# A change to a kernel

A Trainium2 kernel in Tile for eight cores. Each change is traced through the code before it is run; then its result is given, and at the end why.

## The inputs

From the reference program:

~~~python
kernel_name = 'mk_metaformer_d2_conv_nhwc256_r4_7118b2'
~~~

The reference program's inputs, by name, type and shape, before any split over the cores:

~~~text
x: bfloat16 [8, 56, 56, 64]
L0_conv_qkv_w: bfloat16 [192, 64]
L0_conv_qkv_b: bfloat16 [192]
L0_conv_lepe_w: bfloat16 [64, 1, 3, 3]
L0_conv_lepe_b: bfloat16 [64]
L0_conv_out_w: bfloat16 [64, 64]
L0_conv_out_b: bfloat16 [64]
L0_ffn_router_w: bfloat16 [8, 64]
L0_ffn_w1: bfloat16 [8, 64, 64]
L0_ffn_b1: bfloat16 [8, 64]
L0_ffn_w2: bfloat16 [8, 64, 64]
L0_ffn_b2: bfloat16 [8, 64]
L1_conv_kernel: bfloat16 [3, 3, 64, 64]
L1_ffn_gate_w: bfloat16 [64, 8]
L1_ffn_gate_b: bfloat16 [8]
L1_ffn_W1: bfloat16 [8, 64, 128]
L1_ffn_b1: bfloat16 [8, 128]
L1_ffn_W2: bfloat16 [8, 128, 64]
L1_ffn_b2: bfloat16 [8, 64]
~~~

## The kernel

This version passes the check below.

~~~python
import numpy as np
from contextlib import ExitStack
from concourse import mybir
import concourse.bass as bass
F32 = mybir.dt.float32
BF = mybir.dt.bfloat16
F16 = mybir.dt.float16
U32 = mybir.dt.uint32
ALU = mybir.AluOpType
AF = mybir.ActivationFunctionType
AX = mybir.AxisListType
P, T, C = 112, 28, 64
NR = 49
HP = 58
GT = 448
def input_shard_spec():
    return {"x": (("core_a", "core_b", "hbm"), None, None, None)}
def _consts():
    ident = np.eye(128, dtype=np.float16)
    hm = np.zeros((64, 4), np.float32)
    ee = np.zeros((64, 4, 128), np.float32)
    pool = np.zeros((P, 7), np.float16)
    for h in range(8):
        hm[h * 8:(h + 1) * 8, h % 4] = 0.125
        ee[h * 8:(h + 1) * 8, h // 2, (h % 2) * 64:(h % 2) * 64 + 64] = 1.0
    for p in range(P):
        pool[p, (p % 56) // 8] = 1.0
    sel = np.zeros((128, 12, 128), np.float16)
    for u in range(4):
        sel[2 * u, u, :64] = 1.0
        sel[2 * u + 1, u, 64:] = 1.0
    for u in range(8):
        sel[u, 4 + u, :] = 1.0
    cen = (np.eye(64) - np.ones((64, 64)) / 64).astype(np.float16)
    return ident, hm, ee, cen, pool, sel
def kernel(tc, ins, outs):
    nc = tc.nc
    out = outs[0]
    V, S, G, PE, SP = nc.vector, nc.scalar, nc.gpsimd, nc.tensor, nc.sync
    ident_n, hm_n, ee_n, cen_n, pool_n, sel_n = _consts()
    c_ident = nc.inline_tensor(ident_n, name="c_ident")
    c_hm = nc.inline_tensor(hm_n, name="c_hm")
    c_ee = nc.inline_tensor(ee_n, name="c_ee")
    c_pool = nc.inline_tensor(pool_n, name="c_pool")
    c_sel = nc.inline_tensor(sel_n, name="c_sel")
    c_cen = nc.inline_tensor(cen_n, name="c_cen")
    NOSYNC = mybir.DependencyInfo(mybir.DependencyClass.NoSync, mybir.DependencyReason.DATA)
    def after(a, b):
        tc.add_manual_dep(a.ins, b.ins.name, NOSYNC, reason="order")
    with ExitStack() as st:
        cp = st.enter_context(tc.sbuf_pool(name="cp", bufs=1))
        def load(shape, dt, src, name, eng=SP):
            t = cp.tile(shape, dt, name=name)
            eng.dma_start(out=t[:], in_=src)
            return t
        x = cp.tile([P, T, C], BF, name="x_bf")
        xsrc = ins["x"][:, :, :, :].flatten().rearrange("(t p c) -> p t c", p=P, t=T)
        for g in range(4):
            (SP, S)[g % 2].dma_start(out=x[:, g * 7:g * 7 + 7, :], in_=xsrc[:, g * 7:g * 7 + 7, :])
        wqkv = load([64, 3, 64], BF, ins["L0_conv_qkv_w"][:, :].rearrange("(w o) c -> o w c", o=64), "wqkv")
        ident = load([128, 128], F16, c_ident[:, :], "ident", S)
        wqT_b = cp.tile([65, 3, 64], BF, name="wqT_b")
        SP.dma_start(out=wqT_b[64:65, :, :], in_=ins["L0_conv_qkv_b"][:].rearrange("(o w c) -> o w c", o=1, w=3))
        poolm = load([P, 7], F16, c_pool[:, :], "poolm")
        hm = load([64, 4], F32, c_hm[:, :], "hm")
        bq = load([64, 2], BF, ins["L0_conv_qkv_b"][0:128].rearrange("(w o) -> o w", o=64), "bq")
        ee32 = load([64, 4, 128], F32, c_ee[:, :, :], "ee32")
        wo = load([64, 64], BF, ins["L0_conv_out_w"][:, :], "wo")
        lw = load([64, 9], BF, ins["L0_conv_lepe_w"][:, :, :, :].rearrange("c a h w -> c (a h w)"), "lw")
        lb = load([64, 1], BF, ins["L0_conv_lepe_b"][:].rearrange("(c o) -> c o", o=1), "lb")
        ob = load([64, 1], BF, ins["L0_conv_out_b"][:].rearrange("(c o) -> c o", o=1), "ob")
        cen = load([64, 64], F16, c_cen[:, :], "cen")
        sel = load([128, 12, 128], F16, c_sel[:, :, :], "sel")
        rw = load([8, 64], BF, ins["L0_ffn_router_w"][:, :], "rw")
        w1a = cp.tile([65, 8, 64], BF, name="w1a")
        SP.dma_start(out=w1a[0:64], in_=ins["L0_ffn_w1"][:, :, :].rearrange("e i o -> i e o"))
        SP.dma_start(out=w1a[64:65], in_=ins["L0_ffn_b1"][:, :].rearrange("(a e) o -> a e o", a=1))
        w2a = load([128, 4, 64], BF, ins["L0_ffn_w2"][:, :, :].rearrange("(p two) h d -> (two h) p d", two=2), "w2a")
        b2a = load([8, 64], BF, ins["L0_ffn_b2"][:, :], "b2a")
        kw = load([64, 9, 64], BF, ins["L1_conv_kernel"][:, :, :, :].rearrange("a b i o -> i (a b) o"), "kw")
        gw = cp.tile([65, 8], BF, name="gw")
        SP.dma_start(out=gw[0:64], in_=ins["L1_ffn_gate_w"][:, :])
        SP.dma_start(out=gw[64:65], in_=ins["L1_ffn_gate_b"][:].rearrange("(o e) -> o e", o=1))
        w1b = cp.tile([65, 8, 128], BF, name="w1b")
        SP.dma_start(out=w1b[0:64], in_=ins["L1_ffn_W1"][:, :, :].rearrange("e i o -> i e o"))
        SP.dma_start(out=w1b[64:65], in_=ins["L1_ffn_b1"][:, :].rearrange("(a e) o -> a e o", a=1))
        w2b = load([128, 8, 64], BF, ins["L1_ffn_W2"][:, :, :].rearrange("e h d -> h e d"), "w2b")
        b2b = load([8, 64], BF, ins["L1_ffn_b2"][:, :], "b2b")
        def h16(src, shape, name, eng=G):
            t = cp.tile(shape, F16, name=name)
            eng.tensor_copy(t[:], src[:])
            return t
        mhalf = cp.tile([128, T], F32, name="mhalf")
        G.memset(mhalf[:], -0.5)
        phalf = cp.tile([64, 2], F32, name="phalf")
        G.memset(phalf[:], 0.5)
        wqkv_h = h16(wqkv, [64, 3, 64], "wqkv_h", V)
        wqT = cp.tile([65, 3, 64], F16, name="wqT")
        wqTf = cp.tile([65, 2, 64], F32, name="wqTf")
        bdiag = cp.tile([128, 4, 128], BF, name="bdiag")
        nb3 = cp.tile([128, 4], F32, name="nb3")
        vT = cp.tile([128, HP * HP], F16, name="vT")
        V.memset(vT[64:128], 0.0)
        vTs = vT[:].rearrange("c (h w) -> c h w", w=HP)
        zT = cp.tile([128, HP * HP], F16, name="zT")
        V.memset(zT[64:128], 0.0)
        zTs = zT[:].rearrange("c (h w) -> c h w", w=HP)
        kT = cp.tile([64, NR * 64], F16, name="kT")
        qm = cp.tile([64, NR, 4, 64], F16, name="qm")
        va = cp.tile([64, NR, 4, 17], F16, name="va")
        idx = cp.tile([NR, 8], U32, name="idx")
        xR = cp.tile([65, NR, 64], F16, name="xR")
        V.memset(xR[64:65], 1.0)
        V.memset(va[:, :, :, 16:17], 1.0)
        def rstd_(var, eps, pool, n):
            rs = pool.tile([P, n], F32, name="rs")
            G.tensor_scalar(rs[:], var, 1.0 / C, eps, ALU.mult, ALU.add)
            G.tensor_tensor(out=rs[:], in0=rs[:], in1=mhalf[0:P, 0:n], op=ALU.pow)
            return rs
        with tc.psum_pool(name="ps1", bufs=1) as ps, tc.sbuf_pool(name="lnp", bufs=1) as lnp:
            def ptw(shape, dt=F16):
                return ps.tile(shape, dt, name="ptw", bufs=2)
            def pqt(shape, dt=F32):
                return ps.tile(shape, dt, name="pq", bufs=3)
            pxr = ps.tile([64, NR], F32, name="pxr")
            xn = lnp.tile([P, T, C], F16, name="xn")
            xr = lnp.tile([65, NR], F32, name="xr")
            G.memset(xr[64:65, :], 64.0)
            def ln1(g):
                sl = slice(g * 7, g * 7 + 7)
                sm = lnp.tile([P, 7], F32, name="sm", bufs=2)
                xc = lnp.tile([P, 7, C], F32, name="xc", bufs=2)
                sq = lnp.tile([P, 7, C], F32, name="sq", bufs=2)
                vr = lnp.tile([P, 7], F32, name="vr", bufs=2)
                V.tensor_reduce(sm[:], x[:, sl, :], AX.X, ALU.add)
                V.tensor_scalar(sm[:], sm[:], 1.0 / C, None, ALU.mult)
                V.tensor_tensor(out=xc[:], in0=x[:, sl, :], in1=sm[:].unsqueeze(2).broadcast_to([P, 7, C]), op=ALU.subtract)
                S.activation(sq[:], xc[:], AF.Square)
                V.tensor_reduce(vr[:], sq[:], AX.X, ALU.add)
                rs = rstd_(vr[:], 1e-6, lnp, 7)
                V.tensor_tensor(out=xn[:, sl, :], in0=xc[:], in1=rs[:].unsqueeze(2).broadcast_to([P, 7, C]), op=ALU.mult)
            for g in range(4):
                ln1(g)
                if g == 0:
                    for w in range(3):
                        pt = ptw([64, 64])
                        PE.transpose(pt[:], wqkv_h[:, w, :], ident[0:64, 0:64])
                        S.copy(wqT[0:64, w, :], pt[:])
                    V.tensor_copy(wqT[64:65], wqT_b[64:65])
                    V.tensor_copy(wqTf[:], wqT[:, 0:2, :])
                if g == 1:
                    wsq = lnp.tile([64, 2, 64], F32, name="wsq")
                    V.tensor_tensor(out=wsq[:], in0=wqkv[:, 0:2, :], in1=wqkv[:, 0:2, :], op=ALU.mult)
                    qx = lnp.tile([64, 2], F32, name="qx")
                    V.tensor_reduce(qx[:], wsq[:], AX.X, ALU.add)
                    G.tensor_tensor(out=qx[:], in0=qx[:], in1=phalf[:], op=ALU.pow)
                    bn = lnp.tile([64, 2], F32, name="bn")
                    V.tensor_scalar(bn[:], bq[:], -1.0, None, ALU.mult)
                    V.tensor_tensor(out=bn[:], in0=bn[:], in1=bq[:], op=ALU.max)
                    V.tensor_scalar(qx[:], qx[:], 8.05, None, ALU.mult)
                    V.tensor_tensor(out=qx[:], in0=qx[:], in1=bn[:], op=ALU.add)
                    qp = lnp.tile([64, 1], F32, name="qp")
                    V.tensor_tensor(out=qp[:], in0=qx[:, 0:1], in1=qx[:, 1:2], op=ALU.mult)
                    V.tensor_scalar(qp[:], qp[:], 0.2525, 1e-6, ALU.mult, ALU.add)
                    pB = ptw([128, 4], F32)
                    for p in range(4):
                        PE.matmul(pB[:, p:p + 1], ee32[:, p, :], qp[:])
                    bb = lnp.tile([128, 4], BF, name="bb")
                    V.tensor_copy(bb[:], pB[:])
                    V.tensor_scalar(nb3[:], bb[:], -3.0000015, None, ALU.mult)
                    bbf = lnp.tile([128, 4], F32, name="bbf")
                    V.tensor_copy(bbf[:], bb[:])
                    for p in range(4):
                        V.tensor_scalar(bdiag[:, p, :], ident[:], bbf[:, p:p + 1], None, ALU.mult)
            for t in range(T):
                hr = t // 4
                PE.matmul(pxr[:, hr * 7:hr * 7 + 7], xn[:, t, :], poolm[:], start=(t % 4 == 0), stop=(t % 4 == 3))
            V.tensor_copy(xr[0:64], pxr[:])
            qr = lnp.tile([64, 2, NR], F32, name="qr")
            for w in range(2):
                pr = ptw([64, NR], F32)
                PE.matmul(pr[:], wqTf[:, w, :], xr[:])
                V.tensor_scalar(qr[:, w, :], pr[:], 1.0 / 64, None, ALU.mult)
            pa = ptw([NR, NR], F32)
            PE.matmul(pa[:], qr[:, 0, :], qr[:, 1, :])
            ar = lnp.tile([NR, NR], F32, name="ar")
            V.tensor_copy(ar[:], pa[:])
            am = lnp.tile([NR, 8], F32, name="am")
            V.max(am[:], ar[:])
            V.max_index(idx[:], am[:], ar[:])
            ev = [0]
            def evac(dst, src, sc=None):
                ev[0] += 1
                if ev[0] % 2:
                    S.activation(dst, src, AF.Copy, scale=1.0 if sc is None else sc)
                elif sc is None:
                    V.tensor_copy(dst, src)
                else:
                    V.tensor_scalar(dst, src, sc, None, ALU.mult)
            for hr in range(7):
                rs_ = slice(hr * 7, hr * 7 + 7)
                pt = ps.tile([64, 4, P], F16, name="ptp", bufs=2)
                for j in range(4):
                    PE.transpose(pt[:, j, :], xn[:, hr * 4 + j, :], ident[0:P, 0:P])
                evac(xR[0:64, rs_, :].rearrange("c wr (hp wp) -> c hp wr wp", wp=8),
                     pt[:].rearrange("c t p -> c (t p)").rearrange("c (hp wr wp) -> c hp wr wp", hp=8, wp=8))
                reg = xR[:, rs_, :]
                pq = pqt([64, GT])
                PE.matmul(pq[:], wqT[:, 1, :], reg)
                evac(kT[:, hr * GT:(hr + 1) * GT], pq[:])
                pv = pqt([64, 7, 64])
                for wr in range(7):
                    PE.matmul(pv[:, wr, :], reg[:, wr], wqT[:, 2, :])
                evac(va[:, rs_, :, 0:16], pv[:].rearrange("q r (p c) -> q r p c", c=16))
                if hr == 0:
                    pq = pqt([64, GT])
                    PE.matmul(pq[:], wqT[:, 0, :], reg)
                    for h in range(4):
                        evac(qm[:, rs_, h, :], pq[:].rearrange("c (r q) -> c r q", q=64), hm[:, h:h + 1])
        cwTs = [cp.tile([128, GT], F16, name="cwT%d" % i) for i in range(4)]
        cwn = [0]
        wo_h = cp.tile([64, 64], F16, name="wo_h")
        wo_p = cp.tile([64, 2, 4, 8], F16, name="wo_p")
        rw_h = cp.tile([8, 64], F16, name="rw_h")
        lw_f = cp.tile([64, 9], F32, name="lw_f")
        lb_h = cp.tile([64, 1], F16, name="lb_h")
        identb = cp.tile([128, 128], BF, name="identb")
        woT = cp.tile([64, 64], F16, name="woT")
        woTp = cp.tile([32, 2, 64], F16, name="woTp")
        rwT = cp.tile([64, 8], F16, name="rwT")
        at = cp.tile([128, 9, 64], F16, name="at")
        bcol = cp.tile([64, 1], F32, name="bcol")
        w1a_h = cp.tile([128, 8, 64], F16, name="w1a_h")
        w2a_h = cp.tile([128, 4, 64], F16, name="w2a_h")
        b2a_h = cp.tile([8, 64], F16, name="b2a_h")
        gw_h = cp.tile([65, 8], F16, name="gw_h")
        kb = cp.tile([128, 9, 64], F16, name="kb")
        w1b_h = cp.tile([128, 8, 128], F16, name="w1b_h")
        w2b_h = cp.tile([128, 8, 64], F16, name="w2b_h")
        b2b_h = cp.tile([8, 64], F16, name="b2b_h")
        def setup():
            G.tensor_copy(wo_h[:], wo[:])
            G.tensor_copy(wo_p[:], wo[:].rearrange("o (p two d) -> o two p d", two=2, d=8))
            G.tensor_copy(rw_h[:], rw[:])
            for t in cwTs:
                G.memset(t[:], 0.0)
                yield 1
            G.memset(at[64:128], 0.0)
            G.memset(kb[64:128], 0.0)
            yield 1
            G.tensor_copy(lw_f[:], lw[:])
            G.tensor_copy(lb_h[:], lb[:])
            G.tensor_copy(identb[:], ident[:])
            for ts_ in (vTs, zTs):
                G.memset(ts_[0:64, 0:1, :], 0.0)
                G.memset(ts_[0:64, HP - 1:HP, :], 0.0)
                G.memset(ts_[0:64, :, 0:1], 0.0)
                G.memset(ts_[0:64, :, HP - 1:HP], 0.0)
            yield 2
            pt = pss.tile([64, 256], F16, name="pst", bufs=2)
            PE.transpose(pt[:, 0:64], wo_h[:], ident[0:64, 0:64])
            for par in range(2):
                PE.transpose(pt[0:32, 64 + 64 * par:128 + 64 * par], wo_p[:, par].rearrange("o p d -> o (p d)"), ident[0:64, 0:64])
            PE.transpose(pt[:, 192:200], rw_h[:], ident[0:8, 0:8])
            yield 2
            S.copy(woT[:], pt[:, 0:64])
            S.copy(woTp[:], pt[0:32, 64:192].rearrange("c (a o) -> c a o", a=2))
            S.copy(rwT[:], pt[:, 192:200])
            pb = pss.tile([64, 1], F32, name="pst", bufs=2)
            PE.matmul(pb[:], woT[:], lb_h[:])
            yield 2
            V.tensor_tensor(out=bcol[:], in0=pb[:], in1=ob[:], op=ALU.add)
            for k in range(9):
                G.tensor_scalar(at[0:64, k, :], woT[:], lw_f[:, k:k + 1], None, ALU.mult)
            yield 1
            for t in yTa + yTb:
                G.memset(t[64:128], 0.0)
                G.memset(t[64:65], 1.0)
                yield 2
            G.memset(w1a_h[64:128], 0.0)
            G.tensor_copy(w1a_h[0:65], w1a[:])
            yield 2
            G.tensor_copy(w2a_h[:], w2a[:])
            G.tensor_copy(b2a_h[:], b2a[:])
            G.tensor_copy(gw_h[:], gw[:])
            yield 4
            G.tensor_scalar(kb[0:64], kw[:], 0.0, 2.0, ALU.is_ge, ALU.mult)
            yield 4
            G.tensor_scalar(kb[0:64], kb[0:64], -1.0, None, ALU.add)
            yield 4
            G.memset(w1b_h[64:128], 0.0)
            yield 4
            G.tensor_copy(w1b_h[0:65], w1b[:])
            yield 4
            G.tensor_copy(w2b_h[:], w2b[:])
            G.tensor_copy(b2b_h[:], b2b[:])
        xo = cp.tile([P, 7, 4, C], BF, name="xo")
        yTa, yTb = [], []
        for i in range(6):
            ta = cp.tile([128, GT], F16, name="yT%d" % i)
            (yTa, yTb)[i % 2].append(ta)
        pss = st.enter_context(tc.psum_pool(name="pss", bufs=1))
        aw = st.enter_context(tc.sbuf_pool(name="aw", bufs=2))
        pw = st.enter_context(tc.sbuf_pool(name="pw", bufs=2))
        dr = st.enter_context(tc.tile_pool(name="dr", bufs=2, space=bass.MemoryType.DRAM))
        NU = 98
        lock, late, got = [], [], [None]
        tail = []
        kgs, vgs, U, pog, aTg, x1g, x2g, x3g, cwA, cwB, xfg = ({} for _ in range(11))
        def stQ(g):
            rs_ = slice(g * 7, g * 7 + 7)
            pq = pss.tile([64, GT], F32, name="pst", bufs=2)
            PE.matmul(pq[:], wqT[:, 0, :], xR[:, rs_, :])
            yield 2
            src = pq[:].rearrange("c (r q) -> c r q", q=64)
            for h in range(4):
                S.activation(qm[:, rs_, h, :], src, AF.Copy, scale=hm[:, h:h + 1])
                yield 1
        def stV(g):
            pq = pss.tile([64, GT], F32, name="pst", bufs=2)
            PE.matmul(pq[:], wqT[:, 2, :], xR[:, g * 7:g * 7 + 7, :].rearrange("c wr (hp wp) -> c hp wr wp", wp=8))
            yield 2
            S.copy(vTs[0:64, 1 + 8 * g:9 + 8 * g, 1:57], pq[:].rearrange("c (h w) -> c h w", w=56))
        def gather(r):
            kg = aw.tile([64, 4, 64], F16, name="kg", bufs=5)
            vg = aw.tile([128, 2, 4, 17], F16, name="vg", bufs=8)
            late = []
            for i in range(4):
                Q = S if r < 1 and i >= 2 else SP
                rv = Q.value_load(idx[r:r + 1, i:i + 1], min_val=0, max_val=NR - 1)
                Q.dma_start(out=kg[:, i, :], in_=kT[:, bass.ds(rv * 64, 64)])
                def vl(Q=Q, rv=rv, i=i):
                    Q.dma_start(out=vg[(i % 2) * 64:(i % 2) * 64 + 64, i // 2, :, :], in_=va[:, bass.ds(rv, 1), :, :])
                if r < 1:
                    late.append(vl)
                else:
                    vl()
            for f in late:
                f()
            kgs[r], vgs[r] = kg, vg
        def scores(u):
            r, b = divmod(u, 2)
            d = {"sp": pss.tile([128, 2, 256], F32, name="sp", bufs=4)}
            if u >= 14:
                PE.matmul(d["sp"][:], bdiag[:, 0, :], bdiag[:], start=True, stop=True, skip_group_check=True)
            for j in range(2):
                PE.matmul(d["sp"][:, j, :], qm[b * 32:b * 32 + 32, r, 2 * j:2 * j + 2, :], kgs[r][b * 32:b * 32 + 32],
                          start=(j == 0), stop=True, skip_group_check=True)
            d["mk"] = aw.tile([128, 2, 32], F32, name="mk", bufs=5)
            d["nm"] = aw.tile([128, 2], F32, name="nm", bufs=5)
            d["nm2"] = aw.tile([128, 2], F32, name="nm2", bufs=5)
            d["et"] = aw.tile([128, 2], F32, name="et", bufs=4)
            d["e"] = aw.tile([128, 2, 256], F32, name="e", bufs=6)
            U[u] = d
        def mx(u, it):
            for j in range(2):
                V.max(U[u]["mk"][:, j, it * 8:it * 8 + 8], U[u]["sp"][:, j, :])
        def sgn(u, it):
            d = U[u]
            sg = aw.tile([128, 2, 256], BF, name="sg", bufs=6)
            for j in range(2):
                S.activation(sg[:, j, :], d["sp"][:, j, :], AF.Sign, bias=d["mk"][:, j, it * 8 + 7:it * 8 + 8], scale=-1.0)
            d["sg"] = sg
        def acc(u):
            d = U[u]
            sg = d["sg"]
            for j in range(2):
                PE.matmul(d["sp"][:, j, :], bdiag[:, 2 * (u % 2) + j, :], sg[:, j, :], start=False, stop=True, skip_group_check=True)
        lastexp = [None]
        def first(u):
            d = U[u]
            mx(u, 0)
            V.tensor_scalar(d["nm"][:], d["mk"][:, :, 0], -1.0, None, ALU.mult)
            G.tensor_tensor(out=d["nm2"][:], in0=d["nm"][:], in1=nb3[:, 2 * (u % 2):2 * (u % 2) + 2], op=ALU.add)
            for j in range(2):
                S.activation(d["e"][:, j, :], d["sp"][:, j, :], AF.Exp, bias=d["nm"][:, j:j + 1])
            sgn(u, 0)
        def last(u):
            d = U[u]
            mx(u, 3)
            V.tensor_tensor(out=d["et"][:], in0=d["mk"][:, :, 31], in1=d["nm2"][:], op=ALU.add)
        def eexp(u):
            lastexp[0] = S.activation(U[u]["et"][:], U[u]["et"][:], AF.Exp)
        def mask(u, j):
            d = U[u]
            if j == 0:
                d["mm"] = aw.tile([128, 2, 256], F16, name="mm")
                d["pp"] = aw.tile([128, 2, 256], F16, name="pp", bufs=5)
            G.tensor_scalar(d["mm"][:, j, :], d["e"][:, j, :], d["et"][:, j:j + 1], None, ALU.is_ge)
            G.tensor_tensor(out=d["pp"][:, j, :], in0=d["mm"][:, j, :], in1=d["e"][:, j, :], op=ALU.mult)
        R = {}
        done = []
        def ptr(r):
            pT = pss.tile([128, 2, 4, 128], F16, name="pT")
            for p in range(4):
                for hf in range(2):
                    PE.transpose(pT[:, hf, p, :], U[2 * r + p // 2]["pp"][:, p % 2, hf * 128:hf * 128 + 128], ident[:])
            U.pop(2 * r)
            U.pop(2 * r + 1)
            R[r] = [pT]
        def pcopy(r):
            pTs = aw.tile([128, 2, 4, 128], F16, name="pTs")
            V.tensor_copy(pTs[:], R[r][0][:])
            R[r].append(pTs)
        def pvm(r):
            g, k = divmod(r, 7)
            if k == 0:
                pog[g] = pw.tile([128, 7, 4, 17], F32, name="po")
            pv = pss.tile([128, 4, 17], F32, name="pT")
            for p in range(4):
                for hf in range(2):
                    PE.matmul(pv[:, p, :], R[r][1][:, hf, p, :], vgs[r][:, hf, p, :], start=(hf == 0), stop=(hf == 1))
            R[r].append(pv)
        def pvc(r):
            g, k = divmod(r, 7)
            V.tensor_copy(pog[g][:, k], R[r][2][:])
            if k == 6:
                done.append(g)
            R.pop(r)
        def norm(g):
            po = pog[g]
            rec = pw.tile([128, 7, 4, 1], F32, name="rec", bufs=1)
            V.reciprocal(rec[:], po[:, :, :, 16:17])
            o = pw.tile([128, 7, 4, 8], F16, name="o")
            for par in range(2):
                sl = slice(par * 64, par * 64 + 64)
                V.tensor_tensor(out=o[sl], in0=po[sl, :, :, par * 8:par * 8 + 8],
                                in1=rec[sl].broadcast_to([64, 7, 4, 8]), op=ALU.mult)
            oT = pss.tile([32, 7, 2, 64], F16, name="pst", bufs=2)
            for k in range(7):
                PE.transpose(oT[:, k].rearrange("c a q -> c (a q)"), o[:, k].rearrange("q p d -> q (p d)"), ident[:])
            yield 2
            aT = pw.tile([32, 7, 2, 64], F16, name="aT")
            S.copy(aT[:], oT[:])
            aTg[g] = aT
        nb = {"pst": 2, "sp": 4}
        def alt(on):
            return "sp" if late and on else "pst"
        def ln_tok(xT_, eps, src, tag="pst"):
            pc = pss.tile([P, 4, C], F32, name=tag, bufs=nb[tag])
            for j in range(4):
                PE.matmul(pc[:, j, :], xT_[:, j * P:(j + 1) * P], cen[:])
            yield 2
            cc_ = pw.tile([P, 4, C], F32, name="cc_")
            V.tensor_copy(cc_[:], pc[:])
            sq = pw.tile([P, 4, C], F32, name="sq")
            S.activation(sq[:], cc_[:], AF.Square)
            yield 2
            vr = pw.tile([P, 4], F32, name="vr")
            V.tensor_reduce(vr[:], sq[:], AX.X, ALU.add)
            rs = rstd_(vr[:], eps, pw, 4)
            yield 3
            V.tensor_tensor(out=src[:], in0=cc_[:], in1=rs[:].unsqueeze(2).broadcast_to([P, 4, C]), op=ALU.mult)
        def transp4(src, dst, n=C, tag="pst"):
            pt = pss.tile([n, 4, P], F16, name=tag, bufs=nb[tag])
            for j in range(4):
                PE.transpose(pt[:, j, :], src[:, j, :], ident[0:P, 0:P])
            yield 2
            S.copy(dst, pt[:].rearrange("c t p -> c (t p)"))
        def warm():
            f = pss.tile([128, GT], F32, name="sp", bufs=4)
            for _ in range(8):
                PE.matmul(f[:], w1b_h[:, 0, :], w2b_h[:, 0:7, :], start=True, stop=True)
        def take():
            while len(lock) >= (2 if late else 1):
                yield 1
            nm = "pacc" if "pacc" not in lock else "pT"
            lock.append(nm)
            got[0] = nm
        def router(yT_, kk, rhs, renorm, res, tag="pst"):
            pl = pss.tile([P, 4, 8], F32, name=tag, bufs=nb[tag])
            for j in range(4):
                PE.matmul(pl[:, j, :], yT_[0:kk, j * P:(j + 1) * P], rhs)
            sh = [P, 4, 8]
            def tl(name, shape=sh, dt=F32):
                return pw.tile(shape, dt, name=name)
            lg, e1, e2, l2, ex = tl("lg"), tl("e1"), tl("e2"), tl("l2"), tl("ex")
            m1, z, p1, p2, d2 = (tl(n, [P, 4]) for n in ("m1", "z", "p1", "p2", "d2"))
            cw = tl("cw", sh, F16)
            def bc(a):
                return a[:].unsqueeze(2).broadcast_to(sh)
            yield 3
            V.tensor_copy(lg[:], pl[:])
            V.tensor_reduce(m1[:], lg[:], AX.X, ALU.max)
            V.tensor_tensor(out=ex[:], in0=lg[:], in1=bc(m1), op=ALU.subtract)
            V.tensor_scalar(e1[:], ex[:], 0.0, None, ALU.is_ge)
            if tail:
                S.activation(ex[:], ex[:], AF.Tanh, scale=0.5)
                V.tensor_scalar(l2[:], ex[:], -1.0, 1.0, ALU.mult, ALU.add)
                V.reciprocal(l2[:], l2[:])
                V.scalar_tensor_tensor(out=ex[:], in0=ex[:], scalar=1.0, in1=l2[:], op0=ALU.add, op1=ALU.mult)
            else:
                S.activation(ex[:], ex[:], AF.Exp)
            yield 2
            V.scalar_tensor_tensor(out=l2[:], in0=e1[:], scalar=-2.0, in1=ex[:], op0=ALU.mult, op1=ALU.add)
            V.tensor_reduce(z[:], ex[:], AX.X, ALU.add)
            V.tensor_reduce(d2[:], l2[:], AX.X, ALU.max)
            V.reciprocal(p1[:], z[:])
            V.tensor_tensor(out=e2[:], in0=l2[:], in1=bc(d2), op=ALU.is_equal)
            if renorm:
                V.scalar_tensor_tensor(out=z[:], in0=d2[:], scalar=1.0, in1=p1[:], op0=ALU.add, op1=ALU.mult)
                yield 1
                V.tensor_tensor(out=p2[:], in0=d2[:], in1=p1[:], op=ALU.mult)
                V.tensor_scalar(z[:], z[:], 1e-12, None, ALU.max)
                V.reciprocal(z[:], z[:])
                V.tensor_tensor(out=p1[:], in0=p1[:], in1=z[:], op=ALU.mult)
                V.tensor_tensor(out=p2[:], in0=p2[:], in1=z[:], op=ALU.mult)
            else:
                V.tensor_tensor(out=p2[:], in0=d2[:], in1=p1[:], op=ALU.mult)
            yield 1
            V.tensor_tensor(out=e1[:], in0=e1[:], in1=bc(p1), op=ALU.mult)
            V.tensor_tensor(out=e2[:], in0=e2[:], in1=bc(p2), op=ALU.mult)
            V.tensor_tensor(out=cw[:], in0=e1[:], in1=e2[:], op=ALU.add)
            cwT = cwTs[cwn[0] % 4]
            cwn[0] += 1
            yield from transp4(cw, cwT[0:8, :], 8, tag)
            cd = None
            if not tail:
                cd = dr.tile([8, GT], F16, name="cd", bufs=4)
                SP.dma_start(out=cd[:], in_=cwT[0:8, :])
            res.append((cwT, cd))
        def stA(g):
            yield from take()
            bank = got[0]
            px = pss.tile([64, GT], F32, name=bank)
            for k in range(9):
                PE.matmul(px[:], at[:, k, :], vTs[:, 8 * g + k // 3:8 * g + k // 3 + 8, k % 3:k % 3 + 56],
                          start=(k == 0), stop=False, skip_group_check=True)
                if k % 2 == 1:
                    yield 1
            for j in range(4):
                PE.matmul(px[:, j * P:(j + 1) * P], x[:, 4 * g + j, :], identb[0:P, 0:P], start=False, stop=False, skip_group_check=True)
            while g not in done:
                yield 1
            yield from norm(g)
            for par in range(2):
                PE.matmul(px[:], woTp[:, par, :], aTg[g][:, :, par, :].rearrange("c wr (hp wp) -> c hp wr wp", wp=8),
                          start=False, stop=(par == 1), skip_group_check=True)
            yield 2
            x1 = pw.tile([64, GT], F16, name="x1", bufs=2)
            S.activation(x1[:], px[:], AF.Identity, bias=bcol[:])
            lock.remove(bank)
            y = pw.tile([P, 4, C], F16, name="yA")
            yield from ln_tok(x1, 1e-5, y)
            yT = yTa[g % 3]
            yield from transp4(y, yT[0:64, :])
            res = []
            rt = router(yT, 64, rwT[:], True, res)
            yield from (both(rt, ahead(("B", g), "sg", 6, stB(g))) if tail else rt)
            cwT, cd = res[0]
            cb = None
            if cd is not None:
                cb = pw.tile([128, 4, GT], F16, name="cbA", bufs=1)
                for two in range(2):
                    SP.dma_start(out=cb[two * 64:two * 64 + 64],
                                in_=cd[:].rearrange("(u two) n -> two u n", two=2)[two].unsqueeze(0).broadcast_to([64, 4, GT]))
            xs = pw.tile([64, GT], F16, name="xs", bufs=2)
            G.tensor_tensor(out=xs[:], in0=x1[:], in1=yT[0:64, :], op=ALU.add)
            x1g[g], cwA[g] = xs, (cwT, cb)
        def window(stages):
            seq = []
            for mk_ in stages:
                d = mk_()
                seq += [(d, u) for u in range(d["nu"])]
            n = len(seq)
            ph, hT, hs = {}, {}, {}
            for i in range(n + 3):
                if i == 2:
                    yield from take()
                    d = seq[0][0]
                    d["bank"] = got[0]
                    d["pa"] = pss.tile([64, GT], F32, name=d["bank"])
                    for q in range(3):
                        PE.matmul(d["pa"][:], d["w2"][:, q, :], d["yT"][:], start=True, stop=True)
                if i < n:
                    d, u = seq[i]
                    ph[i] = pss.tile([128, GT], F32, name="pst", bufs=2)
                    PE.matmul(ph[i][:], d["w1"](u), d["yT"][:])
                v = i - 1
                if 0 <= v < n:
                    hT[v] = pw.tile([128, GT], F16, name="hT", bufs=4)
                    S.activation(hT[v][:], ph[v][:], AF.Gelu)
                v = i - 3
                if 0 <= v:
                    d, u = seq[v]
                    if u == 0:
                        if "pa" not in d:
                            yield from take()
                            d["bank"] = got[0]
                            d["pa"] = pss.tile([64, GT], F32, name=d["bank"])
                        PE.matmul(d["pa"][:], d["b2"][:], d["cwT"][0:8, :], start=True, stop=False)
                    hs[v] = pw.tile([128, GT], F16, name="hs", bufs=3)
                    V.tensor_tensor(out=hs[v][:], in0=hT[v][:], in1=d["cb"][:, u, :], op=ALU.mult)
                    PE.matmul(d["pa"][:], d["w2"][:, u, :], hs[v][:], start=False, stop=(u == d["nu"] - 1))
                    if u == d["nu"] - 1:
                        V.tensor_tensor(out=d["dst"][:], in0=d["pa"][:], in1=d["resid"], op=ALU.add)
                        lock.remove(d["bank"])
                yield 1
        fin, zdone, pre = set(), set(), {}
        def gel(tag, cap, w1, yT, nu, hT, used):
            for u in range(nu):
                while len(hT) - used[0] >= cap:
                    yield 1
                p = pss.tile([128, GT], F32, name="sp", bufs=4)
                PE.matmul(p[:], w1(u), yT[:])
                t = (pw if tag == "hT" else aw).tile([128, GT], F16, name=tag, bufs=cap)
                after(S.activation(t[:], p[:], AF.Gelu), lastexp[0])
                hT[u] = t
                yield 1
        def ahead(key, tag, cap, mk_):
            d = mk_()
            hT, used = {}, [0]
            pre[key] = dict(hT=hT, used=used, gen=gel(tag, cap, d["w1"], d["yT"], d["nu"], hT, used))
            return pre[key]["gen"]
        def both(main, side):
            for n in main:
                for _ in range(2):
                    next(side, None)
                yield n
        def wtail(key, mk_):
            while key not in pre or key[1] not in (cwA if key[0] == "B" else cwB):
                yield 1
            yield from take()
            bank = got[0]
            d = mk_()
            d.update(pre.pop(key))
            pa = pss.tile([64, GT], F32, name=bank)
            PE.matmul(pa[:], d["b2"][:], d["cwT"][0:8, :], start=True, stop=False)
            for u in range(d["nu"]):
                while u not in d["hT"] or (u + 1 < d["nu"] and u + 1 not in d["hT"]):
                    next(d["gen"])
                if d["cb"] is None:
                    cbp = pss.tile([128, GT], F32, name="sp", bufs=4)
                    PE.matmul(cbp[:], sel[:, (0 if d["nu"] == 4 else 4) + u, :], d["cwT"][:])
                    cbu = cbp[:]
                else:
                    cbu = d["cb"][:, u, :]
                hs = pw.tile([128, GT], F16, name="hs", bufs=3)
                V.tensor_tensor(out=hs[:], in0=d["hT"][u][:], in1=cbu, op=ALU.mult)
                d["used"][0] += 1
                PE.matmul(pa[:], d["w2"][:, u, :], hs[:], start=False, stop=(u == d["nu"] - 1))
                next(d["gen"], None)
                yield 1
            V.tensor_tensor(out=d["dst"][:], in0=pa[:], in1=d["resid"], op=ALU.add)
            lock.remove(bank)
            fin.add(key)
        def wait(key):
            while key not in fin:
                yield 1
        def stB(g):
            def f():
                d = dict(nu=4, w1=lambda u: w1a_h[:, 2 * u:2 * u + 2, :], w2=w2a_h, b2=b2a_h, yT=yTa[g % 3])
                if g not in cwA:
                    return d
                x2g[g] = pw.tile([64, GT], F16, name="x2", bufs=4)
                return dict(d, cwT=cwA[g][0], cb=cwA[g][1], resid=x1g[g][:], dst=x2g[g])
            return f
        def stD(g):
            def f():
                d = dict(nu=8, w1=lambda u: w1b_h[:, u, :], w2=w2b_h, b2=b2b_h, yT=yTb[g % 3])
                if g not in cwB:
                    return d
                xfg[g] = pw.tile([64, GT], F16, name="xf")
                return dict(d, cwT=cwB[g][0], cb=cwB[g][1], resid=x3g[g][:], dst=xfg[g])
            return f
        def stE(g):
            pt = pss.tile([P, 4, C], F16, name="pst", bufs=2)
            xv = xfg[g][:].rearrange("c (p j) -> c j p", j=4)
            for j in range(4):
                PE.transpose(pt[:, j, :], xv[:, j, :], ident[0:64, 0:64])
            yield 2
            V.tensor_copy(xo[:, g], pt[:])
        def stB2(g):
            z = pw.tile([P, 4, C], F16, name="yB")
            yield from ln_tok(x2g[g], 1e-6, z, alt(True))
            yield from transp4(z, zTs[0:64, 1 + 8 * g:9 + 8 * g, 1:57], C, alt(True))
            zdone.add(g)
        def stC(g):
            yield from take()
            bank = got[0]
            px = pss.tile([64, GT], F32, name=bank)
            for k in range(9):
                while k == 6 and g < 6 and g + 1 not in zdone:
                    yield 1
                PE.matmul(px[:], kb[:, k, :], zTs[:, 8 * g + k // 3:8 * g + k // 3 + 8, k % 3:k % 3 + 56],
                          start=(k == 0), stop=False)
                if k % 2 == 1:
                    yield 1
            PE.matmul(px[:], ident[0:64, 0:64], x2g[g][:], start=False, stop=True)
            yield 2
            x3 = pw.tile([64, GT], F16, name="x3", bufs=3)
            S.copy(x3[:], px[:])
            lock.remove(bank)
            y = pw.tile([P, 4, C], F16, name="yC")
            ev_ = g % 2 == 0
            yield from ln_tok(x3, 1e-5, y, alt(ev_))
            yT = yTb[g % 3]
            yield from transp4(y, yT[0:64, :], C, alt(ev_))
            res = []
            rt = router(yT, 65, gw_h[:], False, res, alt(ev_))
            yield from (both(rt, ahead(("D", g), "sg" if g == 6 else "e", 6, stD(g))) if tail else rt)
            cwT, cd = res[0]
            cb = None
            if cd is not None:
                cb = pw.tile([128, 8, GT], F16, name="cbB", bufs=1)
                SP.dma_start(out=cb[:], in_=cd[:].unsqueeze(0).broadcast_to([128, 8, GT]))
            x3g[g], cwB[g] = x3, (cwT, cb)
        def run(*gens):
            for gn in gens:
                yield from gn
        LA = 4
        active, wins = [], []
        def pump():
            for ent in list(active):
                ent[1] -= 1
                while ent[1] <= 0:
                    n = next(ent[0], None)
                    if n is None:
                        active.remove(ent)
                        break
                    ent[1] = n
        def wpump(n):
            for _ in range(n):
                if wins and next(wins[0], None) is None:
                    wins.pop(0)
        with tc.manual_schedule():
            for r in range(LA):
                gather(r)
            scores(0)
            for s in range(NU + 7):
                g, k = divmod(s, 14)
                if s == NU + 2:
                    tail.append(1)
                if s == NU + 6:
                    late.append(1)
                if s % 2 == 0 and s // 2 + LA < NR:
                    gather(s // 2 + LA)
                ok = lambda u: 0 <= u < NU
                if s == 0:
                    active.append([setup(), 1])
                if s == 8:
                    active.append([stV(0), 1])
                if k == 9 and g < 6:
                    active.append([run(stQ(g + 1), stV(g + 1)), 1])
                if k == 1 and 2 <= g < 7:
                    wins.append(window([stB(g - 2)] + ([stD(g - 4)] if g >= 4 else [])))
                if (k == 5 and 1 <= g < 7) or s == NU - 1:
                    active.append([stA(g - 1 if s < NU - 1 else 6), 1])
                if k == 2 and 2 <= g < 7:
                    active.append([run(stB2(g - 2), *([stE(g - 4)] if g >= 4 else []), *([stC(g - 3)] if g >= 3 else [])), 1])
                odd = s % 2
                rr = (s - 6) // 2 if not odd else (s - 7) // 2
                okr = 0 <= rr < NR
                if ok(s - 4):
                    mask(s - 4, 0)
                if ok(s):
                    first(s)
                if ok(s - 3):
                    last(s - 3)
                    eexp(s - 3)
                if ok(s + 1):
                    scores(s + 1)
                pump()
                wpump(3)
                if ok(s):
                    acc(s)
                if not odd and 0 <= rr - 1 < NR:
                    pvc(rr - 1)
                if okr and odd:
                    pcopy(rr)
                pump()
                if ok(s - 4):
                    mask(s - 4, 1)
                if ok(s - 2):
                    mx(s - 2, 2)
                    sgn(s - 2, 2)
                    acc(s - 2)
                if okr and not odd:
                    ptr(rr)
                pump()
                wpump(5)
                if ok(s - 1):
                    mx(s - 1, 1)
                    sgn(s - 1, 1)
                    acc(s - 1)
                if okr and odd:
                    pvm(rr)
                pump()
                wpump(99)
        pieces = [(0, 4), (4, 6), (6, 7)]
        evs = [cp.tile([P, 8, b - a, 4 * C], BF, name="ev%d" % a) for a, b in pieces]
        ov = out[:, :, :, :].rearrange("b h w c -> b (h w c)").rearrange("b (g p f) -> b p g f", g=7, p=P)
        def bcast(i):
            a, b = pieces[i]
            ev = evs[i]
            with tc.collective(replica_groups=[list(range(8))], shared_outs=[ev[:]], sems=1) as cc:
                (recv,) = cc.sems
                cc.remote_dma_broadcast_einops(ev[:].rearrange("p r g f -> p r (g f)"),
                                               xo[:, a:b].rearrange("p g j c -> p (g j c)"),
                                               remote_sem=recv, repeat="R p f -> S p R f")
                cc.wait_inc(recv, 16, acquire=[ev[:]])
        def outs_(i, engs):
            a, b = pieces[i]
            for r in range(8):
                engs[r % len(engs)].dma_start(out=ov[r, :, a:b], in_=evs[i][:, r])
        def drain(*gens):
            gens = list(gens)
            while gens:
                for gn in list(gens):
                    if next(gn, None) is None:
                        gens.remove(gn)
        def send(i):
            bcast(i)
            yield 1
        with ExitStack():
            ahead(("B", 5), "hT", 4, stB(5))
            d3 = ahead(("D", 3), "e", 6, stD(3))
            rest = [gn for gn, _ in active]
            drain(*rest, d3, run(wtail(("B", 5), stB(5)), wtail(("D", 3), stD(3)), stE(3)),
                  run(wait(("B", 5)), stB2(5), stC(4)),
                  run(wtail(("B", 6), stB(6)), send(0), stB2(6)), run(wait(("B", 6)), wtail(("D", 4), stD(4)), stE(4)),
                  run(wait(("B", 6)), stC(5)), run(wait(("D", 4)), stC(6)),
                  run(wtail(("D", 5), stD(5)), stE(5), send(1)), run(wtail(("D", 6), stD(6)), stE(6)))
        outs_(0, [SP])
        bcast(2)
        outs_(1, [SP])
        outs_(2, [S, SP])
~~~

## The check

Each version is built for the chip and then run in the instruction-level simulator with its race detector on. The run must end, and the outputs must be finite and agree with the reference within bounds. A version can fail by a data race, a semaphore race, a deadlock, NaN or inf, wrong values, a read of memory that it has not written, or a refusal by the build. The simulator fills memory that was never written with NaN and refuses most reads of bytes that still belong to an earlier tile. Tile gives a tile its slot at its first write; tiles of one tag take their slots in the order in which the code first writes them, while other ready work may be reordered; a deadlock over slots is found when the kernel is built. The race detector takes semaphore waits and drains, with what follows from them, as order. Queue order serves between TensorE's matmuls and transposes, except in the row-tile case below; on another engine it does not order a compute instruction's write after an earlier compute instruction's read, whatever the distance. It also counts as data races, when nothing orders them, two engines on one PSUM bank and 32-partition quadrant, reads included; two matmuls from different row tiles of one tiling mode into one bank and quadrant; and two Pool instructions in which different Q7 cores both read or both write the same 16 partitions, the cores being counted from each operand's start partition. A wait on an engine's compute instruction covers its earlier compute instructions. Most reads of SBUF or PSUM bytes last written under another tensor's name are refused, padding included.

## Change 1, to the kernel above

~~~diff
--- before.py
+++ after.py
@@ -672,10 +672,12 @@
             V.tensor_copy(xo[:, g], pt[:])
         def stB2(g):
             z = pw.tile([P, 4, C], F16, name="yB")
-            yield from ln_tok(x2g[g], 1e-6, z, alt(True))
-            yield from transp4(z, zTs[0:64, 1 + 8 * g:9 + 8 * g, 1:57], C, alt(True))
+            yield from ln_tok(x2g[g], 1e-6, z)
+            yield from transp4(z, zTs[0:64, 1 + 8 * g:9 + 8 * g, 1:57])
             zdone.add(g)
         def stC(g):
+            while g not in zdone:
+                yield 1
             yield from take()
             bank = got[0]
             px = pss.tile([64, GT], F32, name=bank)
@@ -691,6 +693,7 @@
             x3 = pw.tile([64, GT], F16, name="x3", bufs=3)
             S.copy(x3[:], px[:])
             lock.remove(bank)
+            fin.add(("X", g))
             y = pw.tile([P, 4, C], F16, name="yC")
             ev_ = g % 2 == 0
             yield from ln_tok(x3, 1e-5, y, alt(ev_))
@@ -698,7 +701,7 @@
             yield from transp4(y, yT[0:64, :], C, alt(ev_))
             res = []
             rt = router(yT, 65, gw_h[:], False, res, alt(ev_))
-            yield from (both(rt, ahead(("D", g), "sg" if g == 6 else "e", 6, stD(g))) if tail else rt)
+            yield from (both(rt, ahead(("D", g), *{4: ("e", 6), 5: ("hT", 4), 6: ("sg", 6)}[g], stD(g))) if tail else rt)
             cwT, cd = res[0]
             cb = None
             if cd is not None:
@@ -818,8 +821,8 @@
             rest = [gn for gn, _ in active]
             drain(*rest, d3, run(wtail(("B", 5), stB(5)), wtail(("D", 3), stD(3)), stE(3)),
                   run(wait(("B", 5)), stB2(5), stC(4)),
-                  run(wtail(("B", 6), stB(6)), send(0), stB2(6)), run(wait(("B", 6)), wtail(("D", 4), stD(4)), stE(4)),
-                  run(wait(("B", 6)), stC(5)), run(wait(("D", 4)), stC(6)),
+                  run(wtail(("B", 6), stB(6)), send(0), stB2(6)), run(wait(("B", 6)), stC(5)), run(wait(("B", 6)), stC(6)),
+                  run(wait(("X", 6)), wtail(("D", 4), stD(4)), stE(4)),
                   run(wtail(("D", 5), stD(5)), stE(5), send(1)), run(wtail(("D", 6), stD(6)), stE(6)))
         outs_(0, [SP])
         bcast(2)
~~~

### Trace

1. The diff, hunk by hunk.
- `stB2`: `ln_tok` and `transp4` lose `alt(True)`, so their PSUM tiles carry tag `pst` (2 banks) instead of `sp` (4) once `late` is set.
- `stC` start: a generator loop on `g not in zdone`, before `take()`.
- `stC` after `lock.remove(bank)`: `fin.add(("X", g))`.
- `stC` router: gelu tiles for D4 go to `("e", 6)`, D5 to `("hT", 4)`, D6 to `("sg", 6)`. D5 was on `e`.
- `drain`: `stC(6)` waits on B6 instead of D4, and `wtail(D,4)`, `stE(4)` wait on X6 instead of B6 and stand after `stC(6)`.

2. PSUM tags. Banks: `pst` 2, `sp` 4, `pT` 1, `pacc` 1, eight in all. `pc` is [112,4,64] F32, 1024 bytes; `pt` is [64,4,112] F16, 896 bytes; both fit one bank. Before `late`, `alt(True)` already returned `"pst"`, so only stB2(5) and stB2(6) alter. `pc` is released by `V.tensor_copy(cc_[:], pc[:])` and `pt` by `S.copy`; neither read needs a later `pst` tile. Closed.

3. Does the dictionary raise a KeyError for g=3? It is evaluated only `if tail`, and `tail` fills at s=100. The run holding stC(3) is appended at s=86 (g=6, k=2). There are four pumps per s. stB2(4) ends at pump 10, stE(2) at pump 12, and stC(3) takes its bank there (s=88). `while g not in zdone` passes for 3. Yields at k=1,3,5,7 and then 2 reach pump 18; ln_tok adds 7 and transp4 adds 2, so the router is called at about pump 27, s=92. `tail` is empty, the lookup is skipped. stA(5), appended at s=89, does not hold the lock earlier. Closed.

4. Can the generators in `drain` spin for ever? At most two locks exist in `late`. Write T for the round in which wtail(B,6) adds its key. Up to T the generator schedule is the same as before: stB2(4) has ended before the drain starts, so stC(4)'s new wait passes at once.
- G3 at T emits send(0); stB2(6) yields at T+1 to T+4; `zdone.add(6)` at T+5.
- stC(5) needs 5 in zdone. B5 needs four units from the drain's start, while B6 must wait for stA(6)'s router, so stB2(5) finishes well before T. It takes a bank near T, stops at `k == 6` until T+5, and releases at T+7.
- stC(6) waits for 6 in zdone without a lock, takes at T+5, yields T+5 to T+9, releases and adds X6 at T+10.
- wtail(D,4) takes only after X6. stB2 takes no lock, so stC(5) holding one while waiting for it is no cycle.
All waits end; no spin.

5. Suspicion: `send(1)` broadcasts `xo[:, 4:6]`, but `xo[:, 4]` comes from stE(4), now delayed to after X6. Tile derives dependences from the order in which code emits accesses, so a send emitted first would read unwritten bytes. Count.
- stC(5): x3 at T+7; ln_tok yields T+7 to T+9; transp4 at T+10; router (renorm False) yields T+11, T+12, T+13, its transp4 T+14; `cwB[5]` at T+15.
- wtail(D,4): cwB[4] is set near T+5 by stC(4). It starts at T+10, after stC(6) in the list of the same round; eight units yield T+10 to T+17; the final add is at T+18, stE(4) transposes and yields, and `V.tensor_copy(xo[:, g], pt[:])` is emitted at T+19.
- wtail(D,5): starts T+15, with D4 holding one bank and the other free; units yield T+15 to T+22; stE(5) at T+23; its copy and then bcast(1) at T+24.
The write at T+19 precedes the send at T+24, five rounds of margin. Even a delay of D4's start by one or two rounds leaves it ahead. send(0) needs stE(3), whose schedule up to T is unchanged. bcast(2) comes after the drain, so xo[:,6] is there.

6. `x3` has bufs=3. With D4 delayed, x3[4], x3[5] and x3[6] live together until their `resid` reads. x3[6] takes the slot of x3[3], last read by wtail(D,3) at its final add. That wtail follows B5 in G1 and takes a lock near stB2(5)'s time; its eight units are over before T+10. Exactly three live; no cycle.

7. `yTb[g % 3]`: stC(6) rewrites yTb[0], used by g=3. D3's gelu matmuls are emitted by the end of wtail(D,3), earlier than stC(6)'s transp4 at T+14. D4 still reads yTb[1] for units 6 and 7, and D5 yTb[2]; nothing rewrites those. Closed.

8. `cwTs` rotate by four. Router completions end as C3, A5, A6, C4, C5, C6. C5 reuses C3's tile and C6 reuses A5's; wtail(D,3) and wtail(B,5) have already been emitted. D4's, D5's and D6's tiles are not overwritten, although D4 reads its own late through `sel`.

9. Gelu slots. D4 on `e` (6): after D3 is consumed, its six tiles fit, and tile 6 follows `d["used"][0] += 1`. D5 on `hT` (pw, bufs 4, same shape [128,448] F16): B5's four tiles are read before `fin.add(("B",5))`, and stC(5) now waits for zdone 5, which follows that. `both` steps `gel` eight times, which stops at four tiles. In wtail the condition needs u and u+1 present; with used=u, tiles u to u+3 fit, so `next(d["gen"])` is not asked past its end. The tag test `pw if tag == "hT" else aw` picks the pool with that tag. D6 on `sg`: B6's four tiles are consumed before. Does a blocked Gelu hold an `sp` bank in a cycle? Each tile's slot is freed by a last reader already emitted ahead of it, so no.

10. Convolution data. stC(5) at k<6 reads zTs rows 40 to 48; rows from 49 on belong to stB2(6), awaited at k=6. stC(6) reads rows 48 to 57: 48 from stB2(5), 49 to 56 from stB2(6), 57 from the border memset. All emitted before. The ident matmul reads x2g[6], written by wtail(B,6).

11. Other small tiles: `yC`, `cc_`, `sq`, `lg` and `cw` have two slots; stC(5) and stC(6) run about three rounds apart, and stC(4)'s router ends near T+5. `xf` has two: xf[4] is read by stE(4) at T+18, before xf[6] is written at about T+26. `hs` has three, each freed by its matmul into `pa`. Two wtails at a time use distinct banks, `pacc` and `pT`, by `take`. Different banks do not collide, as the Trainium skill's PSUM page states. No new engine, operand form or space appears.

12. Weighing: no certain fault was found. The riskiest access is bcast(1)'s read of xo[:,4], closed by stE(4)'s copy at T+19 against T+24; next is the full use of the three x3 slots, closed by wtail(D,3) finishing before T+10. A slot cycle in the reordered tail is the remaining possibility. The forecast is a pass.

Verdict before the run: it passes the check (chance of passing: 87 in 100).

### Result

The version passed the check.

## Why change 1 passed

A near version deadlocked:

~~~text
concourse.bass_interp.DeadlockException: Deadlock detected!
Tile e_10079 (needed by I-10080, InstActivation from kernel.py::607) is waiting for a slot of tag 'e' (without tag= or offset=, a tile's tag is its name) of pool 'aw' (bufs=6); all of that tag's slots are held by e_10054, e_10075, e_9951, e_9955, e_9971, e_9975.
Tile sp_10115 (needed by I-10116, InstMatmult from kernel.py::634) is waiting for a slot of tag 'sp' (without tag= or offset=, a tile's tag is its name) of pool 'pss' (bufs=4); all of that tag's slots are held by sp_10077, sp_10090, sp_10102, sp_10106.
If the tiles on a line above must be live at the same time, raise bufs= for their tag or give some of them another tag.
[cut]
~~~

From that version to this one:

~~~diff
--- before.py
+++ after.py
@@ -702,5 +702,5 @@
             res = []
             rt = router(yT, 65, gw_h[:], False, res, alt(ev_))
-            yield from (both(rt, ahead(("D", g), "sg" if g == 6 else "e", 6, stD(g))) if tail else rt)
+            yield from (both(rt, ahead(("D", g), *{4: ("e", 6), 5: ("hT", 4), 6: ("sg", 6)}[g], stD(g))) if tail else rt)
             cwT, cd = res[0]
             cb = None
~~~

The place most easily broken is the slots for the early Gelu tiles. Moving `wtail(("D", 4), stD(4))` behind `wait(("X", 6))` delays the multiplies that free D4's tiles, while stC(5)'s router is already issuing D5's Gelus through `ahead`.

`gel` caps each consumer separately: `len(hT) - used[0] >= cap`. With D4 and D5 both on `("e", 6)`, each may keep six tiles outstanding in one ring of six. The lookup `{4: ("e", 6), 5: ("hT", 4), 6: ("sg", 6)}[g]` gives each its own tag, with a cap equal to that ring's `bufs`, so the frees for a tag come from the one consumer still using it.

The near version differs only there: D5 stayed on `e`. Its message shows an `e` tile wanted by an Activation with all six slots held, and an `sp` tile wanted by a matmul with all four banks held. The likely chain is that D5's Gelus wait for `e` slots held by D4, their unread matmul results keep `sp` banks, and D4's next matmul into `sp` (`cbp`: the message's line 634, counted back from line 672 in the first diff) cannot start, so D4's multiplies free nothing. The message does not name which consumer holds each tile. Tile's rule, that same-tag tiles are first written in code order, closes the cycle.

On a chip. No chip run of this version is shown, and a pass in the simulator leaves that open.

The trace in hindsight. Step 9 decided it: separate tags for D4, D5 and D6, with caps matching the rings. It did not say that two consumers on `e` would each apply a cap of six, which is the fault the lookup avoids.

Step 4's lock bound agrees with `take`. Steps 4 to 6 count rounds from the order of `drain`'s list and the lock waits, and a recount from the code gives the same T+19 and T+24; no run shown prints these rounds. The pass settles, in the build and the simulator, the doubts on `xo` order, `x3` slots and the `sp` cycle.

To carry over. When a consumer is delayed behind another producer whose per-consumer cap equals `bufs`, check that the two do not share a tag, and that the blocked producer does not also hold the PSUM banks the delayed consumer needs.
